# A change to a kernel

A Trainium2 kernel in Tile for eight cores. Each change is traced through the code before it is run; then its result is given, and at the end why.

## The inputs

From the reference program:

~~~python
kernel_name = 'mk_xattn_ffn_d1_seqx_r8_7d4d0a'
~~~

The reference program's inputs, by name, type and shape, before any split over the cores:

~~~text
x: bfloat16 [32, 128, 128]
ctx_1024: bfloat16 [32, 128, 128]
L0_xattn_W_qkv: bfloat16 [128, 3072]
L0_xattn_W_out: bfloat16 [1024, 128]
L0_xattn_b_out: bfloat16 [128]
L0_ffn_Wg: bfloat16 [16, 128]
L0_ffn_bg: bfloat16 [16]
L0_ffn_Wgu: bfloat16 [16, 128, 256]
L0_ffn_bgu: bfloat16 [16, 256]
L0_ffn_Wd: bfloat16 [16, 128, 128]
L0_ffn_bd: bfloat16 [16, 128]
~~~

## The kernel

This version passes the check below.

~~~python
import concourse.bass as bass
from concourse import mybir
from concourse.dve_ops import TENSOR_ADD_SAT
F32 = mybir.dt.float32
BF = mybir.dt.bfloat16
FH = mybir.dt.float16
ACT = mybir.ActivationFunctionType
ALU = mybir.AluOpType
AX = mybir.AxisListType
ENG = mybir.EngineType
B8 = ("core_a", "core_b", "hbm")
NB, NH, NE, T = 4, 16, 16, 512
NNEG = 11
ORDER = [0, 1, 11, 2, 3, 12, 4, 5, 13, 6, 7, 14, 8, 9, 15, 10]
DVE_H = (4, 11)
GMAX = 11.914 / (1.0 + 2.718281828459045 ** -11.914)
def input_shard_spec():
    return {"x": (B8, None, None), "ctx_1024": (B8, None, None)}
def kernel(tc, ins, outs):
    nc = tc.nc
    x, ctx = ins["x"], ins["ctx_1024"]
    out = outs[0]
    V, S, P, G = nc.vector, nc.scalar, nc.tensor, nc.gpsimd
    with tc.sbuf_pool(name="const", bufs=1) as cp, tc.sbuf_pool(name="work", bufs=3) as wp, \
            tc.tile_pool(name="ps", bufs=1, space=bass.MemoryType.PSUM) as pp, \
            tc.manual_schedule(engines={ENG.PE, ENG.Activation, ENG.DVE}):
        def big(dt=F32):
            return pp.tile([128, 2, 512 if dt == F32 else 1024], dt, tag="big", name="big", bufs=2)
        x2p = pp.tile([128, NB, 128], F32, name="x2p")
        po = pp.tile([128, 2, 512], F32, name="po")
        pt = pp.tile([128, 2, 512], FH, name="pt")
        xt = cp.tile([128, NB, 128], BF, name="xt")
        ct = cp.tile([128, NB, 128], BF, name="ct")
        wqkv = cp.tile([128, 3072], BF, name="wqkv")
        wout = cp.tile([128, 8, 128], BF, name="wout")
        wgu = cp.tile([128, NE, 256], BF, name="wgu")
        wd = cp.tile([128, NE, 128], BF, name="wd")
        sm = cp.tile([16, 128 + 256], BF, name="sm")
        bd = cp.tile([128, 128], BF, name="bd")
        brow = cp.tile([128, 128 + 16], BF, name="brow")
        W = ins["L0_xattn_W_qkv"]
        S.preload_act_table_set("natural_log_exp_and_others")
        idh = cp.tile([128, 128], FH, name="idh")
        idb = cp.tile([128, 128], BF, name="idb")
        one0 = cp.tile([128, 128], BF, name="one0")
        epsr = cp.tile([128, 1], F32, name="epsr")
        v = cp.tile([128, NB, NH, 65], FH, name="v")
        sel = cp.tile([128, NE, 128], FH, name="sel")
        cwT = cp.tile([128, T], FH, name="cwT")
        wz = cp.tile([128, T], BF, name="wz")
        V.memset(idh[:], 0.0)
        V.memset(wz[:], 0.0)
        V.memset(epsr[:], 1e-5)
        V.memset(brow[:], 0.0)
        V.memset(bd[:], 0.0)
        V.memset(one0[:], 0.0)
        V.memset(one0[0:1], 1.0)
        nc.sync.dma_start(out=xt[:], in_=x[:, :, :].rearrange("b p d -> p b d"))
        S.dma_start(out=ct[:], in_=ctx[:, :, :].rearrange("b p d -> p b d"))
        nc.sync.dma_start(out=wqkv[:, 1024:2048], in_=W[:, 1024:2048])
        S.dma_start(out=wqkv[:, 2048:3072], in_=W[:, 2048:3072])
        nc.sync.dma_start(out=wqkv[:, 0:1024], in_=W[:, 0:1024])
        nc.sync.dma_start(out=wout[:], in_=ins["L0_xattn_W_out"][:, :].rearrange("(c p) d -> p c d", p=128))
        nc.sync.dma_start(out=sm[:, 0:128], in_=ins["L0_ffn_Wg"][:, :])
        nc.sync.dma_start(out=sm[:, 128:384], in_=ins["L0_ffn_bgu"][:, :])
        nc.sync.dma_start(out=brow[0:1, 0:128], in_=ins["L0_xattn_b_out"][:].unsqueeze(0))
        nc.sync.dma_start(out=brow[0:1, 128:144], in_=ins["L0_ffn_bg"][:].unsqueeze(0))
        nc.sync.dma_start(out=bd[0:16], in_=ins["L0_ffn_bd"][:, :])
        nc.sync.dma_start(out=wgu[:], in_=ins["L0_ffn_Wgu"][:, :, :].rearrange("e h f -> h e f"))
        nc.sync.dma_start(out=wd[:], in_=ins["L0_ffn_Wd"][:, :, :].rearrange("e f h -> f e h"))
        G.affine_select(out=idh[:], in_=idh[:], pattern=[[-1, 128]], compare_op=ALU.not_equal,
                        fill=1.0, base=0, channel_multiplier=1)
        V.tensor_copy(idb[:], idh[:])
        G.memset(v[:, :, :, 64:65], 1.0)
        G.memset(cwT[:], 0.0)
        G.memset(sel[:], 0.0)
        for lo, hi, f in ((0, NNEG, -1.0 / 1.702), (NNEG, NE, 1.0 / 1.702)):
            G.affine_select(out=sel[:, lo:hi], in_=sel[:, lo:hi], pattern=[[-1, hi - lo], [0, 128]],
                            compare_op=ALU.not_equal, fill=f, base=-lo, channel_multiplier=1)
        pw = big()
        for i in range(7):
            P.matmul(pw[:, i % 2], wz[:, 0:128], wz[:], start=True, stop=True)
        rsall = cp.tile([128, 2, NB], F32, name="rsall")
        mvall = cp.tile([128, 2, NB, 2], F32, name="mvall")
        def ln_stats(src, bs, k):
            st = wp.tile([128, NB, 6], F32, name="st")
            for b in bs:
                V.bn_stats(out=st[:, b], in_=src[:, b])
            for b in bs:
                V.bn_aggr(out=mvall[:, k, b], in_=st[:, b])
        def ln_rstd(bs, k):
            s = slice(bs[0], bs[-1] + 1)
            lv = wp.tile([128, NB], F32, name="lv")
            S.activation(lv[:, s], mvall[:, k, s, 1], ACT.Ln, bias=epsr[:])
            S.activation(rsall[:, k, s], lv[:, s], ACT.Exp, scale=-0.5)
        def ln_apply(dst, src, b, k, eng):
            eng.tensor_scalar(out=dst[:, b], in0=src[:, b], scalar1=mvall[:, k, b, 0:1], scalar2=rsall[:, k, b:b + 1],
                              op0=ALU.subtract, op1=ALU.mult)
        xn = cp.tile([128, NB, 128], FH, name="xn")
        cT = cp.tile([128, T], BF, name="cT")
        xnT = cp.tile([128, T], FH, name="xnT")
        kT = cp.tile([128, 8, T], FH, name="kT")
        qT = cp.tile([128, 8, T], FH, name="qT")
        def cp_to(eng, o, i):
            if eng == "A":
                S.copy(o, i)
            else:
                V.tensor_copy(o, i)
        ring = [0]
        def ptile():
            ring[0] += 1
            return po if ring[0] % 3 == 0 else big()
        def evac(eng, outs_, p):
            if len(eng) == 1:
                cp_to(eng, outs_[2], p[:])
            else:
                for i in range(2):
                    cp_to(eng[i], outs_[i], p[:, i])
        def proj(kind, j, eng):
            p = ptile()
            if kind == "v":
                for i in range(2):
                    P.matmul(p[:, i], cT[:, j * 128:(j + 1) * 128], wqkv[:, 2048 + i * 512:2048 + (i + 1) * 512], start=True, stop=True)
                for i in range(2):
                    cp_to(eng[i], v[:, j, i * 8:i * 8 + 8, 0:64], p[:, i].rearrange("p (h d) -> p h d", d=64))
                return
            dst, base, rhs = (kT, 1024, cT) if kind == "k" else (qT, 0, xnT)
            for i in range(2):
                P.matmul(p[:, i], wqkv[:, base + (j + i) * 128:base + (j + i + 1) * 128], rhs[:], start=True, stop=True)
            for i in range(2):
                cp_to(eng[i], dst[:, j + i], p[:, i])
        ln_stats(xt, [0, 1], 0)
        ln_rstd([0, 1], 0)
        ln_stats(xt, [2, 3], 0)
        ln_rstd([2, 3], 0)
        p = big(BF)
        for b in range(NB):
            P.transpose(p[:, 0, b * 128:(b + 1) * 128], ct[:, b], idb[:])
        S.copy(cT[:], p[:, 0, 0:T])
        ln_apply(xn, xt, 0, 0, V)
        ln_apply(xn, xt, 1, 0, V)
        ln_apply(xn, xt, 2, 0, V)
        ln_apply(xn, xt, 3, 0, V)
        proj("k", 0, "AA")
        p = big(FH)
        for b in range(NB):
            P.transpose(p[:, 0, b * 128:(b + 1) * 128], xn[:, b], idh[:])
        V.tensor_copy(xnT[:], p[:, 0, 0:T])
        proj("k", 2, "AV")
        proj("q", 0, "VA")
        proj("v", 0, "AV")
        proj("q", 2, "VA")
        proj("k", 4, "AV")
        proj("q", 4, "VA")
        rcall = cp.tile([128, NB, NH], F32, name="rcall")
        pd, et, ot, oTt = {}, {}, {}, {}
        pov = po[:, :, 0:260].rearrange("p a (h d) -> p a h d", d=65)
        def hb(n):
            return n % 2, n // 2
        def rcv(n, a):
            hf, b = hb(n)
            return rcall[:, b, hf * 8 + a * 4:hf * 8 + a * 4 + 4]
        def dots(n):
            hf, b = hb(n)
            bs = slice(b * 128, (b + 1) * 128)
            pd[n] = big()
            for i in range(8):
                r = slice((i % 2) * 64, (i % 2) * 64 + 64)
                j = hf * 4 + i // 2
                P.matmul(pd[n][:, i % 2, (i // 2) * 128:(i // 2 + 1) * 128], kT[r, j, bs], qT[r, j, bs], start=True, stop=True)
        def expo(n):
            et[n] = wp.tile([128, 2, 4, 128], BF, name="e")
            S.activation(et[n][:].rearrange("p a h q -> p a (h q)"), pd[n][:], ACT.Exp, scale=0.125)
        def av(n, a):
            hf, b = hb(n)
            for i in range(a * 4, a * 4 + 4):
                P.matmul(po[:, a, (i % 4) * 65:(i % 4) * 65 + 65], et[n][:, i % 2, i // 2], v[:, b, hf * 8 + i], start=True, stop=True)
        def rec(n, a):
            V.reciprocal(rcv(n, a), pov[:, a, :, 64])
        def norm(n, a):
            if a == 0:
                ot[n] = wp.tile([128, 2, 4, 64], FH, name="o")
            V.tensor_tensor(out=ot[n][:, a], in0=pov[:, a, :, 0:64], in1=rcv(n, a).unsqueeze(2).to_broadcast([128, 4, 64]), op=ALU.mult)
        def tr(n):
            of = ot[n][:].rearrange("p a h d -> p (a h d)")
            for j in range(4):
                P.transpose(pt[:, n % 2, j * 128:(j + 1) * 128], of[:, j * 128:(j + 1) * 128], idh[:])
        def oev(n, eng):
            oTt[n] = wp.tile([128, 4, 128], FH, name="oT")
            cp_to(eng, oTt[n][:].rearrange("p j q -> p (j q)"), pt[:, n % 2])
        def outp(n):
            hf, b = hb(n)
            for j in range(4):
                P.matmul(x2p[:, b], oTt[n][:, j], wout[:, hf * 4 + j], start=False, stop=False, skip_group_check=True)
        xn2 = cp.tile([128, NB, 128], FH, name="xn2")
        xn2T = cp.tile([128, T], FH, name="xn2T")
        wgT = cp.tile([128, 16], BF, name="wgT")
        bs17 = cp.tile([128, 16], F32, name="bs17")
        b7 = cp.tile([128, 16], F32, name="b7")
        bu1 = cp.tile([128, 16], F32, name="bu1")
        m8 = cp.tile([128, NB, 8], F32, name="m8")
        mid = cp.tile([128, NB], F32, name="mid")
        lg = cp.tile([128, NB, 16], F32, name="lg")
        mk = cp.tile([128, NB, 16], F32, name="mk")
        cw = cp.tile([128, NB, 16], FH, name="cw")
        plv = po[:, 0, 448:512].rearrange("p (b e) -> p b e", b=NB)
        def prep():
            pb = big(BF)
            P.transpose(pb[:, 0, 0:16], sm[:, 0:128], idb[0:16, 0:16])
            P.transpose(pb[:, 0, 16:32], sm[:, 128:384:2], idb[0:16, 0:16])
            P.transpose(pb[:, 0, 32:48], sm[:, 129:384:2], idb[0:16, 0:16])
            V.tensor_copy(wgT[:], pb[:, 0, 0:16])
            V.tensor_scalar(out=bs17[:], in0=pb[:, 0, 16:32], scalar1=1.702, scalar2=None, op0=ALU.mult)
            V.tensor_scalar(out=b7[:], in0=pb[:, 0, 32:48], scalar1=-1.0, scalar2=7.0, op0=ALU.mult, op1=ALU.add)
            V.tensor_scalar(out=bu1[:], in0=pb[:, 0, 32:48], scalar1=1.0, scalar2=None, op0=ALU.add)
        def x2init():
            for b in range(NB):
                P.matmul(x2p[:, b], idb[:], xt[:, b], start=(b == 0), stop=False, skip_group_check=True)
                P.matmul(x2p[:, b], one0[:], brow[:, 0:128], start=False, stop=False, skip_group_check=True)
        def xn2tr(b):
            P.transpose(pt[:, b % 2, 0:128], xn2[:, b], idh[:])
        def xn2ev(b):
            V.tensor_copy(xn2T[:, b * 128:(b + 1) * 128], pt[:, b % 2, 0:128])
        def logits(b):
            P.matmul(plv[:, b], xn2T[:, b * 128:(b + 1) * 128], wgT[:], start=True, stop=False)
            P.matmul(plv[:, b], one0[:], brow[:, 128:144], start=False, stop=True)
        def route(b):
            V.max(out=m8[:, b], in_=plv[:, b])
            V.tensor_tensor(out=mid[:, b:b + 1], in0=m8[:, b, 0:1], in1=m8[:, b, 1:2], op=ALU.add)
            V.tensor_scalar(out=mk[:, b], in0=plv[:, b], scalar1=m8[:, b, 1:2], scalar2=0.5, op0=ALU.is_ge, op1=ALU.mult)
            V.tensor_scalar(out=lg[:, b], in0=plv[:, b], scalar1=2.0, scalar2=mid[:, b:b + 1], op0=ALU.mult, op1=ALU.subtract)
        extra = {-2: [("k", 6, "AV"), ("q", 6, "VA"), ("v", 1, "AV")], -1: [("v", 2, "AV"), ("v", 3, "VA")]}
        for n in range(-2, 8):
            done = n - 1 if n >= 2 and n % 2 == 0 else None
            if n + 2 < 8:
                dots(n + 2)
                expo(n + 2)
            for kind, j, eng in extra.get(n, []):
                proj(kind, j, eng)
            if n == -1:
                x2init()
            if 0 <= n + 1 < 8:
                av(n + 1, 0)
                av(n + 1, 1)
            if 0 <= n - 1:
                outp(n - 1)
            if done is not None:
                ln_stats(x2p, [done // 2], 1)
                ln_rstd([done // 2], 1)
            if 0 <= n + 1 < 8:
                rec(n + 1, 0)
                rec(n + 1, 1)
            if 0 <= n:
                tr(n)
                oev(n, "A" if n % 4 < 3 else "V")
            if 0 <= n + 1 < 8:
                norm(n + 1, 0)
                norm(n + 1, 1)
            if n == 0:
                prep()
            if done is not None:
                ln_apply(xn2, x2p, done // 2, 1, V)
            if n >= 3 and n % 2 == 1:
                b = (n - 3) // 2
                xn2tr(b)
                xn2ev(b)
            if n >= 4 and n % 2 == 0:
                logits((n - 4) // 2)
                route((n - 4) // 2)
        outp(7)
        ln_stats(x2p, [3], 1)
        ln_rstd([3], 1)
        S.preload_act_table_set("silu_and_others")
        logits(2)
        route(2)
        ln_apply(xn2, x2p, 3, 1, V)
        xn2tr(3)
        xn2ev(3)
        logits(3)
        pgs, ss, us, ht = {}, {}, {}, {}
        def gu(i):
            e = ORDER[i]
            pgs[i] = big()
            P.matmul(pgs[i][:, 0], wgu[:, e, 0:256:2], xn2T[:], start=True, stop=True)
            P.matmul(pgs[i][:, 1], wgu[:, e, 1:256:2], xn2T[:], start=True, stop=True)
        def gate(i):
            e = ORDER[i]
            ss[i] = wp.tile([128, T], BF, name="s", bufs=5)
            S.activation(ss[i][:], pgs[i][:, 0], ACT.Silu, scale=1.702, bias=bs17[:, e:e + 1])
            us[i] = wp.tile([128, T], BF, name="u", bufs=5)
            if e < NNEG:
                r = wp.tile([128, T], FH, name="r", bufs=4)
                S.activation(r[:], pgs[i][:, 1], ACT.Relu, scale=-1.0, bias=b7[:, e:e + 1])
                V.tensor_scalar(out=us[i][:], in0=r[:], scalar1=8.0, scalar2=6.0, op0=ALU.subtract, op1=ALU.min)
            else:
                V.custom_op(TENSOR_ADD_SAT, out=us[i][:], in0=pgs[i][:, 1], in1=bu1[:, e:e + 1].to_broadcast([128, T]), s0=8.0, s1=-6.0)
        def selmm(i):
            P.matmul(po[:, i % 2], sel[:, ORDER[i]], cwT[:], start=True, stop=True)
        def mul(i):
            sc = wp.tile([128, T], BF, name="sc")
            V.scalar_tensor_tensor(out=sc[:], in0=ss[i][:], scalar=GMAX, in1=po[:, i % 2], op0=ALU.min, op1=ALU.mult)
            ht[i] = wp.tile([128, T], BF, name="h")
            (V if i in DVE_H else G).tensor_tensor(out=ht[i][:], in0=sc[:], in1=us[i][:], op=ALU.mult)
        def down(i):
            for b in range(NB):
                P.matmul(x2p[:, b], ht[i][:, b * 128:(b + 1) * 128], wd[:, ORDER[i]], start=False, stop=(i == NE - 1),
                         skip_group_check=True)
        gu(0)
        gu(1)
        route(3)
        th = cp.tile([128, NB, 16], F32, name="th")
        S.activation(th[:], lg[:], ACT.Tanh, scale=0.5)
        V.scalar_tensor_tensor(out=cw[:], in0=th[:], scalar=1.0, in1=mk[:], op0=ALU.add, op1=ALU.mult)
        for b in range(NB):
            P.transpose(pt[0:16, 0, b * 128:(b + 1) * 128], cw[:, b], idh[:])
        V.tensor_copy(cwT[0:16], pt[0:16, 0])
        gate(0)
        gate(1)
        selmm(0)
        selmm(1)
        for b in range(NB):
            P.matmul(x2p[:, b], cwT[:, b * 128:(b + 1) * 128], bd[:], start=False, stop=False, skip_group_check=True)
        gu(2)
        for i in range(NE):
            if i + 2 < NE:
                gate(i + 2)
            mul(i)
            if i + 3 < NE:
                gu(i + 3)
            if i + 2 < NE:
                selmm(i + 2)
            if i >= 1:
                down(i - 1)
        down(NE - 1)
        mine = cp.tile([128, T], BF, name="mine")
        x2f = x2p[:].rearrange("p b d -> p (b d)")
        V.tensor_copy(mine[:, 0:256], x2f[:, 0:256])
        S.copy(mine[:, 256:512], x2f[:, 256:512])
        every = cp.tile([128, 8, T], BF, name="every")
        with tc.collective(replica_groups=[list(range(8))], shared_outs=[every[:]], sems=1) as cc:
            (recv,) = cc.sems
            cc.remote_dma_broadcast_einops(every[:], mine[:], remote_sem=recv, repeat="R p f -> S p R f")
            cc.wait_inc(recv, 16, acquire=[every[:]])
        for i in range(2):
            (nc.sync if i else S).dma_start(out=out[i * 16:(i + 1) * 16].rearrange("rb p d -> p rb d"),
                                            in_=every[:, i * 4:(i + 1) * 4].rearrange("p r (b d) -> p (r b) d", b=4))
~~~

## The check

Each version is built for the chip and then run in the instruction-level simulator with its race detector on. The run must end, and the outputs must be finite and agree with the reference within bounds. A version can fail by a data race, a semaphore race, a deadlock, NaN or inf, wrong values, a read of memory that it has not written, or a refusal by the build. The simulator fills memory that was never written with NaN and refuses most reads of bytes that still belong to an earlier tile. Tile gives a tile its slot at its first write; tiles of one tag take their slots in the order in which the code first writes them, while other ready work may be reordered; a deadlock over slots is found when the kernel is built. The race detector takes semaphore waits and drains, with what follows from them, as order. Queue order serves between TensorE's matmuls and transposes, except in the row-tile case below; on another engine it does not order a compute instruction's write after an earlier compute instruction's read, whatever the distance. It also counts as data races, when nothing orders them, two engines on one PSUM bank and 32-partition quadrant, reads included; two matmuls from different row tiles of one tiling mode into one bank and quadrant; and two Pool instructions in which different Q7 cores both read or both write the same 16 partitions, the cores being counted from each operand's start partition. A wait on an engine's compute instruction covers its earlier compute instructions. Most reads of SBUF or PSUM bytes last written under another tensor's name are refused, padding included.

## Change 1, to the kernel above

~~~diff
--- before.py
+++ after.py
@@ -24,11 +24,11 @@
     with tc.sbuf_pool(name="const", bufs=1) as cp, tc.sbuf_pool(name="work", bufs=3) as wp, \
             tc.tile_pool(name="ps", bufs=1, space=bass.MemoryType.PSUM) as pp, \
             tc.manual_schedule(engines={ENG.PE, ENG.Activation, ENG.DVE}):
-        def big(dt=F32):
-            return pp.tile([128, 2, 512 if dt == F32 else 1024], dt, tag="big", name="big", bufs=2)
-        x2p = pp.tile([128, NB, 128], F32, name="x2p")
-        po = pp.tile([128, 2, 512], F32, name="po")
-        pt = pp.tile([128, 2, 512], FH, name="pt")
+        def bank(dt=F32):
+            return pp.tile([128, 512 if dt == F32 else 1024], dt, tag="bk", name="bk", bufs=6)
+        def half():
+            return pp.tile([128, 512], FH, tag="pt", name="pt", bufs=2)
+        x2p = [pp.tile([128, 128], F32, name=f"x2p{b}") for b in range(NB)]
         xt = cp.tile([128, NB, 128], BF, name="xt")
         ct = cp.tile([128, NB, 128], BF, name="ct")
         wqkv = cp.tile([128, 3072], BF, name="wqkv")
@@ -77,15 +77,17 @@
         for lo, hi, f in ((0, NNEG, -1.0 / 1.702), (NNEG, NE, 1.0 / 1.702)):
             G.affine_select(out=sel[:, lo:hi], in_=sel[:, lo:hi], pattern=[[-1, hi - lo], [0, 128]],
                             compare_op=ALU.not_equal, fill=f, base=-lo, channel_multiplier=1)
-        pw = big()
+        pw = bank()
         for i in range(7):
-            P.matmul(pw[:, i % 2], wz[:, 0:128], wz[:], start=True, stop=True)
+            P.matmul(pw[:], wz[:, 0:128], wz[:], start=True, stop=True)
+        xl = [xt[:, b] for b in range(NB)]
+        xl2 = [t[:] for t in x2p]
         rsall = cp.tile([128, 2, NB], F32, name="rsall")
         mvall = cp.tile([128, 2, NB, 2], F32, name="mvall")
         def ln_stats(src, bs, k):
             st = wp.tile([128, NB, 6], F32, name="st")
             for b in bs:
-                V.bn_stats(out=st[:, b], in_=src[:, b])
+                V.bn_stats(out=st[:, b], in_=src[b])
             for b in bs:
                 V.bn_aggr(out=mvall[:, k, b], in_=st[:, b])
         def ln_rstd(bs, k):
@@ -94,7 +96,7 @@
             S.activation(lv[:, s], mvall[:, k, s, 1], ACT.Ln, bias=epsr[:])
             S.activation(rsall[:, k, s], lv[:, s], ACT.Exp, scale=-0.5)
         def ln_apply(dst, src, b, k, eng):
-            eng.tensor_scalar(out=dst[:, b], in0=src[:, b], scalar1=mvall[:, k, b, 0:1], scalar2=rsall[:, k, b:b + 1],
+            eng.tensor_scalar(out=dst[:, b], in0=src[b], scalar1=mvall[:, k, b, 0:1], scalar2=rsall[:, k, b:b + 1],
                               op0=ALU.subtract, op1=ALU.mult)
         xn = cp.tile([128, NB, 128], FH, name="xn")
         cT = cp.tile([128, T], BF, name="cT")
@@ -106,46 +108,33 @@
                 S.copy(o, i)
             else:
                 V.tensor_copy(o, i)
-        ring = [0]
-        def ptile():
-            ring[0] += 1
-            return po if ring[0] % 3 == 0 else big()
-        def evac(eng, outs_, p):
-            if len(eng) == 1:
-                cp_to(eng, outs_[2], p[:])
-            else:
-                for i in range(2):
-                    cp_to(eng[i], outs_[i], p[:, i])
         def proj(kind, j, eng):
-            p = ptile()
-            if kind == "v":
-                for i in range(2):
-                    P.matmul(p[:, i], cT[:, j * 128:(j + 1) * 128], wqkv[:, 2048 + i * 512:2048 + (i + 1) * 512], start=True, stop=True)
-                for i in range(2):
-                    cp_to(eng[i], v[:, j, i * 8:i * 8 + 8, 0:64], p[:, i].rearrange("p (h d) -> p h d", d=64))
-                return
-            dst, base, rhs = (kT, 1024, cT) if kind == "k" else (qT, 0, xnT)
             for i in range(2):
-                P.matmul(p[:, i], wqkv[:, base + (j + i) * 128:base + (j + i + 1) * 128], rhs[:], start=True, stop=True)
-            for i in range(2):
-                cp_to(eng[i], dst[:, j + i], p[:, i])
-        ln_stats(xt, [0, 1], 0)
+                p = bank()
+                if kind == "v":
+                    P.matmul(p[:], cT[:, j * 128:(j + 1) * 128], wqkv[:, 2048 + i * 512:2048 + (i + 1) * 512], start=True, stop=True)
+                    cp_to(eng[i], v[:, j, i * 8:i * 8 + 8, 0:64], p[:].rearrange("p (h d) -> p h d", d=64))
+                    continue
+                dst, base, rhs = (kT, 1024, cT) if kind == "k" else (qT, 0, xnT)
+                P.matmul(p[:], wqkv[:, base + (j + i) * 128:base + (j + i + 1) * 128], rhs[:], start=True, stop=True)
+                cp_to(eng[i], dst[:, j + i], p[:])
+        ln_stats(xl, [0, 1], 0)
         ln_rstd([0, 1], 0)
-        ln_stats(xt, [2, 3], 0)
+        ln_stats(xl, [2, 3], 0)
         ln_rstd([2, 3], 0)
-        p = big(BF)
-        for b in range(NB):
-            P.transpose(p[:, 0, b * 128:(b + 1) * 128], ct[:, b], idb[:])
-        S.copy(cT[:], p[:, 0, 0:T])
-        ln_apply(xn, xt, 0, 0, V)
-        ln_apply(xn, xt, 1, 0, V)
-        ln_apply(xn, xt, 2, 0, V)
-        ln_apply(xn, xt, 3, 0, V)
+        p = bank(BF)
+        for b in range(NB):
+            P.transpose(p[:, b * 128:(b + 1) * 128], ct[:, b], idb[:])
+        S.copy(cT[:], p[:, 0:T])
+        ln_apply(xn, xl, 0, 0, V)
+        ln_apply(xn, xl, 1, 0, V)
+        ln_apply(xn, xl, 2, 0, V)
+        ln_apply(xn, xl, 3, 0, V)
         proj("k", 0, "AA")
-        p = big(FH)
-        for b in range(NB):
-            P.transpose(p[:, 0, b * 128:(b + 1) * 128], xn[:, b], idh[:])
-        V.tensor_copy(xnT[:], p[:, 0, 0:T])
+        p = bank(FH)
+        for b in range(NB):
+            P.transpose(p[:, b * 128:(b + 1) * 128], xn[:, b], idh[:])
+        V.tensor_copy(xnT[:], p[:, 0:T])
         proj("k", 2, "AV")
         proj("q", 0, "VA")
         proj("v", 0, "AV")
@@ -153,8 +142,7 @@
         proj("k", 4, "AV")
         proj("q", 4, "VA")
         rcall = cp.tile([128, NB, NH], F32, name="rcall")
-        pd, et, ot, oTt = {}, {}, {}, {}
-        pov = po[:, :, 0:260].rearrange("p a (h d) -> p a h d", d=65)
+        pd, et, ot, oTt, pot, ptt, pl = {}, {}, {}, {}, {}, {}, {}
         def hb(n):
             return n % 2, n // 2
         def rcv(n, a):
@@ -163,35 +151,40 @@
         def dots(n):
             hf, b = hb(n)
             bs = slice(b * 128, (b + 1) * 128)
-            pd[n] = big()
+            pd[n] = [bank(), bank()]
             for i in range(8):
                 r = slice((i % 2) * 64, (i % 2) * 64 + 64)
                 j = hf * 4 + i // 2
-                P.matmul(pd[n][:, i % 2, (i // 2) * 128:(i // 2 + 1) * 128], kT[r, j, bs], qT[r, j, bs], start=True, stop=True)
+                P.matmul(pd[n][i % 2][:, (i // 2) * 128:(i // 2 + 1) * 128], kT[r, j, bs], qT[r, j, bs], start=True, stop=True)
         def expo(n):
-            et[n] = wp.tile([128, 2, 4, 128], BF, name="e")
-            S.activation(et[n][:].rearrange("p a h q -> p a (h q)"), pd[n][:], ACT.Exp, scale=0.125)
+            et[n] = [wp.tile([128, 4, 128], BF, name=f"e{a}") for a in range(2)]
+            for a in range(2):
+                S.activation(et[n][a][:].rearrange("p h q -> p (h q)"), pd[n][a][:], ACT.Exp, scale=0.125)
         def av(n, a):
             hf, b = hb(n)
-            for i in range(a * 4, a * 4 + 4):
-                P.matmul(po[:, a, (i % 4) * 65:(i % 4) * 65 + 65], et[n][:, i % 2, i // 2], v[:, b, hf * 8 + i], start=True, stop=True)
+            pot[n, a] = bank()
+            for i in range(4):
+                P.matmul(pot[n, a][:, i * 65:i * 65 + 65], et[n][a][:, i], v[:, b, hf * 8 + 2 * i + a], start=True, stop=True)
+        def pov(n, a):
+            return pot[n, a][:, 0:260].rearrange("p (h d) -> p h d", d=65)
         def rec(n, a):
-            V.reciprocal(rcv(n, a), pov[:, a, :, 64])
+            V.reciprocal(rcv(n, a), pov(n, a)[:, :, 64])
         def norm(n, a):
             if a == 0:
-                ot[n] = wp.tile([128, 2, 4, 64], FH, name="o")
-            V.tensor_tensor(out=ot[n][:, a], in0=pov[:, a, :, 0:64], in1=rcv(n, a).unsqueeze(2).to_broadcast([128, 4, 64]), op=ALU.mult)
+                ot[n] = wp.tile([128, 4, 2, 64], FH, name="o")
+            V.tensor_tensor(out=ot[n][:, :, a], in0=pov(n, a)[:, :, 0:64], in1=rcv(n, a).unsqueeze(2).to_broadcast([128, 4, 64]), op=ALU.mult)
         def tr(n):
-            of = ot[n][:].rearrange("p a h d -> p (a h d)")
+            of = ot[n][:].rearrange("p h a d -> p (h a d)")
+            ptt[n] = half()
             for j in range(4):
-                P.transpose(pt[:, n % 2, j * 128:(j + 1) * 128], of[:, j * 128:(j + 1) * 128], idh[:])
+                P.transpose(ptt[n][:, j * 128:(j + 1) * 128], of[:, j * 128:(j + 1) * 128], idh[:])
         def oev(n, eng):
             oTt[n] = wp.tile([128, 4, 128], FH, name="oT")
-            cp_to(eng, oTt[n][:].rearrange("p j q -> p (j q)"), pt[:, n % 2])
+            cp_to(eng, oTt[n][:].rearrange("p j q -> p (j q)"), ptt[n][:])
         def outp(n):
             hf, b = hb(n)
             for j in range(4):
-                P.matmul(x2p[:, b], oTt[n][:, j], wout[:, hf * 4 + j], start=False, stop=False, skip_group_check=True)
+                P.matmul(x2p[b][:], oTt[n][:, j], wout[:, hf * 4 + j], start=False, stop=False, skip_group_check=True)
         xn2 = cp.tile([128, NB, 128], FH, name="xn2")
         xn2T = cp.tile([128, T], FH, name="xn2T")
         wgT = cp.tile([128, 16], BF, name="wgT")
@@ -203,32 +196,34 @@
         lg = cp.tile([128, NB, 16], F32, name="lg")
         mk = cp.tile([128, NB, 16], F32, name="mk")
         cw = cp.tile([128, NB, 16], FH, name="cw")
-        plv = po[:, 0, 448:512].rearrange("p (b e) -> p b e", b=NB)
         def prep():
-            pb = big(BF)
-            P.transpose(pb[:, 0, 0:16], sm[:, 0:128], idb[0:16, 0:16])
-            P.transpose(pb[:, 0, 16:32], sm[:, 128:384:2], idb[0:16, 0:16])
-            P.transpose(pb[:, 0, 32:48], sm[:, 129:384:2], idb[0:16, 0:16])
-            V.tensor_copy(wgT[:], pb[:, 0, 0:16])
-            V.tensor_scalar(out=bs17[:], in0=pb[:, 0, 16:32], scalar1=1.702, scalar2=None, op0=ALU.mult)
-            V.tensor_scalar(out=b7[:], in0=pb[:, 0, 32:48], scalar1=-1.0, scalar2=7.0, op0=ALU.mult, op1=ALU.add)
-            V.tensor_scalar(out=bu1[:], in0=pb[:, 0, 32:48], scalar1=1.0, scalar2=None, op0=ALU.add)
+            pb = bank(BF)
+            P.transpose(pb[:, 0:16], sm[:, 0:128], idb[0:16, 0:16])
+            P.transpose(pb[:, 16:32], sm[:, 128:384:2], idb[0:16, 0:16])
+            P.transpose(pb[:, 32:48], sm[:, 129:384:2], idb[0:16, 0:16])
+            V.tensor_copy(wgT[:], pb[:, 0:16])
+            V.tensor_scalar(out=bs17[:], in0=pb[:, 16:32], scalar1=1.702, scalar2=None, op0=ALU.mult)
+            V.tensor_scalar(out=b7[:], in0=pb[:, 32:48], scalar1=-1.0, scalar2=7.0, op0=ALU.mult, op1=ALU.add)
+            V.tensor_scalar(out=bu1[:], in0=pb[:, 32:48], scalar1=1.0, scalar2=None, op0=ALU.add)
         def x2init():
             for b in range(NB):
-                P.matmul(x2p[:, b], idb[:], xt[:, b], start=(b == 0), stop=False, skip_group_check=True)
-                P.matmul(x2p[:, b], one0[:], brow[:, 0:128], start=False, stop=False, skip_group_check=True)
+                P.matmul(x2p[b][:], idb[:], xt[:, b], start=(b == 0), stop=False, skip_group_check=True)
+                P.matmul(x2p[b][:], one0[:], brow[:, 0:128], start=False, stop=False, skip_group_check=True)
         def xn2tr(b):
-            P.transpose(pt[:, b % 2, 0:128], xn2[:, b], idh[:])
+            ptt["x", b] = half()
+            P.transpose(ptt["x", b][:, 0:128], xn2[:, b], idh[:])
         def xn2ev(b):
-            V.tensor_copy(xn2T[:, b * 128:(b + 1) * 128], pt[:, b % 2, 0:128])
+            V.tensor_copy(xn2T[:, b * 128:(b + 1) * 128], ptt["x", b][:, 0:128])
         def logits(b):
-            P.matmul(plv[:, b], xn2T[:, b * 128:(b + 1) * 128], wgT[:], start=True, stop=False)
-            P.matmul(plv[:, b], one0[:], brow[:, 128:144], start=False, stop=True)
+            pl[b] = bank()
+            P.matmul(pl[b][:, 0:16], xn2T[:, b * 128:(b + 1) * 128], wgT[:], start=True, stop=False)
+            P.matmul(pl[b][:, 0:16], one0[:], brow[:, 128:144], start=False, stop=True)
         def route(b):
-            V.max(out=m8[:, b], in_=plv[:, b])
+            L = pl[b][:, 0:16]
+            V.max(out=m8[:, b], in_=L)
             V.tensor_tensor(out=mid[:, b:b + 1], in0=m8[:, b, 0:1], in1=m8[:, b, 1:2], op=ALU.add)
-            V.tensor_scalar(out=mk[:, b], in0=plv[:, b], scalar1=m8[:, b, 1:2], scalar2=0.5, op0=ALU.is_ge, op1=ALU.mult)
-            V.tensor_scalar(out=lg[:, b], in0=plv[:, b], scalar1=2.0, scalar2=mid[:, b:b + 1], op0=ALU.mult, op1=ALU.subtract)
+            V.tensor_scalar(out=mk[:, b], in0=L, scalar1=m8[:, b, 1:2], scalar2=0.5, op0=ALU.is_ge, op1=ALU.mult)
+            V.tensor_scalar(out=lg[:, b], in0=L, scalar1=2.0, scalar2=mid[:, b:b + 1], op0=ALU.mult, op1=ALU.subtract)
         extra = {-2: [("k", 6, "AV"), ("q", 6, "VA"), ("v", 1, "AV")], -1: [("v", 2, "AV"), ("v", 3, "VA")]}
         for n in range(-2, 8):
             done = n - 1 if n >= 2 and n % 2 == 0 else None
@@ -245,7 +240,7 @@
             if 0 <= n - 1:
                 outp(n - 1)
             if done is not None:
-                ln_stats(x2p, [done // 2], 1)
+                ln_stats(xl2, [done // 2], 1)
                 ln_rstd([done // 2], 1)
             if 0 <= n + 1 < 8:
                 rec(n + 1, 0)
@@ -259,7 +254,7 @@
             if n == 0:
                 prep()
             if done is not None:
-                ln_apply(xn2, x2p, done // 2, 1, V)
+                ln_apply(xn2, xl2, done // 2, 1, V)
             if n >= 3 and n % 2 == 1:
                 b = (n - 3) // 2
                 xn2tr(b)
@@ -268,58 +263,60 @@
                 logits((n - 4) // 2)
                 route((n - 4) // 2)
         outp(7)
-        ln_stats(x2p, [3], 1)
+        ln_stats(xl2, [3], 1)
         ln_rstd([3], 1)
         S.preload_act_table_set("silu_and_others")
         logits(2)
         route(2)
-        ln_apply(xn2, x2p, 3, 1, V)
+        ln_apply(xn2, xl2, 3, 1, V)
         xn2tr(3)
         xn2ev(3)
         logits(3)
-        pgs, ss, us, ht = {}, {}, {}, {}
+        pgs, ss, us, ht, pcs = {}, {}, {}, {}, {}
         def gu(i):
             e = ORDER[i]
-            pgs[i] = big()
-            P.matmul(pgs[i][:, 0], wgu[:, e, 0:256:2], xn2T[:], start=True, stop=True)
-            P.matmul(pgs[i][:, 1], wgu[:, e, 1:256:2], xn2T[:], start=True, stop=True)
+            pgs[i] = [bank(), bank()]
+            for k in range(2):
+                P.matmul(pgs[i][k][:], wgu[:, e, k:256:2], xn2T[:], start=True, stop=True)
         def gate(i):
             e = ORDER[i]
             ss[i] = wp.tile([128, T], BF, name="s", bufs=5)
-            S.activation(ss[i][:], pgs[i][:, 0], ACT.Silu, scale=1.702, bias=bs17[:, e:e + 1])
+            S.activation(ss[i][:], pgs[i][0][:], ACT.Silu, scale=1.702, bias=bs17[:, e:e + 1])
             us[i] = wp.tile([128, T], BF, name="u", bufs=5)
             if e < NNEG:
                 r = wp.tile([128, T], FH, name="r", bufs=4)
-                S.activation(r[:], pgs[i][:, 1], ACT.Relu, scale=-1.0, bias=b7[:, e:e + 1])
+                S.activation(r[:], pgs[i][1][:], ACT.Relu, scale=-1.0, bias=b7[:, e:e + 1])
                 V.tensor_scalar(out=us[i][:], in0=r[:], scalar1=8.0, scalar2=6.0, op0=ALU.subtract, op1=ALU.min)
             else:
-                V.custom_op(TENSOR_ADD_SAT, out=us[i][:], in0=pgs[i][:, 1], in1=bu1[:, e:e + 1].to_broadcast([128, T]), s0=8.0, s1=-6.0)
+                V.custom_op(TENSOR_ADD_SAT, out=us[i][:], in0=pgs[i][1][:], in1=bu1[:, e:e + 1].to_broadcast([128, T]), s0=8.0, s1=-6.0)
         def selmm(i):
-            P.matmul(po[:, i % 2], sel[:, ORDER[i]], cwT[:], start=True, stop=True)
+            pcs[i] = bank()
+            P.matmul(pcs[i][:], sel[:, ORDER[i]], cwT[:], start=True, stop=True)
         def mul(i):
             sc = wp.tile([128, T], BF, name="sc")
-            V.scalar_tensor_tensor(out=sc[:], in0=ss[i][:], scalar=GMAX, in1=po[:, i % 2], op0=ALU.min, op1=ALU.mult)
+            V.scalar_tensor_tensor(out=sc[:], in0=ss[i][:], scalar=GMAX, in1=pcs[i][:], op0=ALU.min, op1=ALU.mult)
             ht[i] = wp.tile([128, T], BF, name="h")
             (V if i in DVE_H else G).tensor_tensor(out=ht[i][:], in0=sc[:], in1=us[i][:], op=ALU.mult)
         def down(i):
             for b in range(NB):
-                P.matmul(x2p[:, b], ht[i][:, b * 128:(b + 1) * 128], wd[:, ORDER[i]], start=False, stop=(i == NE - 1),
+                P.matmul(x2p[b][:], ht[i][:, b * 128:(b + 1) * 128], wd[:, ORDER[i]], start=False, stop=(i == NE - 1),
                          skip_group_check=True)
         gu(0)
         gu(1)
         route(3)
+        pcw = half()
         th = cp.tile([128, NB, 16], F32, name="th")
         S.activation(th[:], lg[:], ACT.Tanh, scale=0.5)
         V.scalar_tensor_tensor(out=cw[:], in0=th[:], scalar=1.0, in1=mk[:], op0=ALU.add, op1=ALU.mult)
         for b in range(NB):
-            P.transpose(pt[0:16, 0, b * 128:(b + 1) * 128], cw[:, b], idh[:])
-        V.tensor_copy(cwT[0:16], pt[0:16, 0])
+            P.transpose(pcw[0:16, b * 128:(b + 1) * 128], cw[:, b], idh[:])
+        V.tensor_copy(cwT[0:16], pcw[0:16])
         gate(0)
         gate(1)
         selmm(0)
         selmm(1)
         for b in range(NB):
-            P.matmul(x2p[:, b], cwT[:, b * 128:(b + 1) * 128], bd[:], start=False, stop=False, skip_group_check=True)
+            P.matmul(x2p[b][:], cwT[:, b * 128:(b + 1) * 128], bd[:], start=False, stop=False, skip_group_check=True)
         gu(2)
         for i in range(NE):
             if i + 2 < NE:
@@ -333,9 +330,8 @@
                 down(i - 1)
         down(NE - 1)
         mine = cp.tile([128, T], BF, name="mine")
-        x2f = x2p[:].rearrange("p b d -> p (b d)")
-        V.tensor_copy(mine[:, 0:256], x2f[:, 0:256])
-        S.copy(mine[:, 256:512], x2f[:, 256:512])
+        for b in range(NB):
+            cp_to("VA"[b % 2], mine[:, b * 128:(b + 1) * 128], x2p[b][:])
         every = cp.tile([128, 8, T], BF, name="every")
         with tc.collective(replica_groups=[list(range(8))], shared_outs=[every[:]], sems=1) as cc:
             (recv,) = cc.sems
~~~

### Trace

1. The diff, hunk by hunk.
 - `big` (tag "big", 2 slots), `po` and `pt` go. `bank` (tag "bk", `bufs=6`), `half` (tag "pt", `bufs=2`) and four tiles `x2p0`..`x2p3` of [128, 128] F32 come in.
 - The warm-up goes to one tile `pw`. `xl` and `xl2` become lists of views.
 - `ln_stats` and `ln_apply` index `src[b]`.
 - `proj` takes one bank per half; `ptile` and `evac` go.
 - `dots`, `expo`, `av`, `rec` and `norm` work per parity `a`; `ot` becomes [128, 4, 2, 64].
 - `prep`, `x2init`, `xn2tr`, `logits` and `route` are renamed onto the new tiles.
 - `gu`, `gate`, `selmm`, `mul`, `down` and the `pcw` transposes follow.
 - The tail copies four `x2p[b]` into `mine`.

2. Head order. `dots` writes head i of a half to `pd[n][i % 2]`, column block `i // 2`. `expo` copies parity a to `et[n][a]`. Does `av` pair the right values? For a=1, i=2 it reads `et[n][1][:, 2]`, which is head 2*2+1 = 5, and `v[:, b, hf * 8 + 2 * i + a]`, which is hf*8+5. They agree. For a=0, i=0 it is head 0, and for a=1, i=3 head 7 on both sides. `norm` writes `ot[n][:, :, a]`, and the flattening `p (h a d)` puts head 2h+a at columns (2h+a)*64, which is the order that `wout[:, hf * 4 + j]` expects. `rcv(n, a)` holds four reciprocals that only `norm(n, a)` reads. The reordering is sound.

3. Row tiles in `dots`. Heads with i%2=0 use partitions 0..63 and heads with i%2=1 use 64..127. The two go to `pd[n][0]` and `pd[n][1]`, separate 2 KiB tiles. No two row tiles write one bank through this code.

4. LayerNorm inputs. `xl[b]` is `xt[:, b]`, and `xl2[b]` is `x2p[b][:]`; both are [128, 128]. The reads match the earlier slices. This closes.

5. Operand shapes. `wgu[:, e, k:256:2]` gives 128 columns for k=0 (0..254) and for k=1 (1..255), as before. `pcw[0:16, ...]` is written over 4*128 = 512 columns of FH, and `cwT[0:16]` is [16, 512]. `half()` only creates the tile; its slot comes at the first transpose. Transposes write the input dtype: FH into FH, and BF into `bank(BF)`. GpSimd reads `sc` and `us` in SBUF only. These close.

6. Space in PSUM, in bytes per partition. The Trainium skill's PSUM page gives 8 banks of 2 KiB, 16,384 bytes. Before: `x2p` 4*128*4 = 2048, one bank; `po` 2*512*4 = 4096, two banks; `pt` 2*512*2 = 2048, one bank; `big` 2 slots of 4096, four banks. The sum is 1+2+1+4 = 8, exactly full.

7. After. `bk`: 512*4 = 2048 for F32 and 1024*2 = 2048 for BF or FH; six slots make 6 banks. `pt`: 512*2 = 1024 bytes, two slots. `x2p0`..`x2p3`: 128*4 = 512 bytes each, four different names in a pool with `bufs=1`. By raw bytes this is 12288 + 2048 + 2048 = 16384, which would be exactly full. Does each tile take only its raw bytes? A PSUM tile is padded to whole banks, and two live tiles do not share a bank. So `pt` takes 2 banks and the four `x2p` tiles take 4. The total is 6+2+4 = 12 banks, 24,576 bytes, against 16,384. It exceeds the memory by four banks.

8. Could the names share a slot and bring the sum down? `name=f"x2p{b}"` gives four distinct names, and no `tag=` is passed, so each has its own slot. All four live together anyway: `x2init` writes them all and `down(15)` writes them all at the end. Even if they shared one slot, `bk` and `pt` would take 8 banks already and the ninth would be missing. The pool does not fit under either reading.

9. Was the pool sized for packing? `start=(b == 0)` in `x2init` points that way: only the first matmul into `x2p[0]` clears the written-bits, and `x2p[1]`..`x2p[3]` start with `start=False`. That works only if all four lie in one bank, since the Trainium skill's PSUM page says a first matmul clears the bits of the whole 2 KiB bank on the quadrants it writes, and of that bank only. With a bank each, tiles 1..3 would accumulate onto whatever bits and data that bank already held, which is a second fault behind the first.

10. If tiles were instead packed, what would follow? `ln_apply(xn2, xl2, 0, 1, V)` at n=2 reads `x2p[0]` on VectorE, while `outp(2)` at n=3 writes `x2p[1]` from TensorE. In the passing version both were one tensor in one bank, whose accesses are serialised. As separate tensors nothing printed ties the `ln_apply` read at n=2 to that write, and the same PSUM page counts two engines on one bank and quadrant as a collision. The same holds for the two `half` slots, with `xn2tr(0)` writing beside `oev(3)` reading at n=3. So the packed reading fails also, as a race.

11. Slots of `bk`. At n=-2 the order is `dots(0)` two, then six from three `proj` calls, each evacuated directly after its matmul; six slots turn over. In the FFN loop `gu(i+3)` follows `gate(i+2)` and `selmm(i+2)` follows `mul(i)`; before the loop `gu(0..2)` and `selmm(0..1)` take eight tiles, of which `gate(0)` and `gate(1)` free four before `selmm(0)`. No cycle shows up.

12. Weighing. The data flow of the head reordering is right. The space is not: 12 bank-sized slots in 8 banks, certain on every schedule and met when the kernel is built, before any race or value can show. The race of step 10 needs sub-bank packing, and the missing `start` of step 9 needs the tiles to fit. The forecast is a refusal by the build for lack of PSUM.

Verdict before the run: the build refuses it (chance of passing: 4 in 100).

### Result

The version was refused by the build.

~~~text
ValueError: Not enough space for pool "ps" with 24 kb per partition, max_allocated=0 in MemoryType.PSUM. There was 8 banks left
Pool allocated at kernel.py:30
~~~

## Trying a fix

Step 7 found it: the message's 24 kb for pool "ps" is its 12 banks, against "8 banks left". A repair must remove four: one `x2p` tile viewed four ways saves three and also cures step 9; `bufs=5` on `bk` saves one and keeps both `pt` slots.

~~~diff
--- before.py
+++ after.py
@@ -26,8 +26,9 @@
             tc.manual_schedule(engines={ENG.PE, ENG.Activation, ENG.DVE}):
         def bank(dt=F32):
-            return pp.tile([128, 512 if dt == F32 else 1024], dt, tag="bk", name="bk", bufs=6)
+            return pp.tile([128, 512 if dt == F32 else 1024], dt, tag="bk", name="bk", bufs=5)
         def half():
             return pp.tile([128, 512], FH, tag="pt", name="pt", bufs=2)
-        x2p = [pp.tile([128, 128], F32, name=f"x2p{b}") for b in range(NB)]
+        x2t = pp.tile([128, NB, 128], F32, name="x2p")
+        x2p = [x2t[:, b] for b in range(NB)]
         xt = cp.tile([128, NB, 128], BF, name="xt")
         ct = cp.tile([128, NB, 128], BF, name="ct")
~~~

The pool becomes 5 + 2 + 1 = 8 banks, exactly full. `start=(b == 0)` again clears the one bank for all four blocks, whose accesses are serialised as one tensor's. The new risk is a slot deadlock: `logits(3)`, `gu(0)` and `gu(1)` hold 1 + 2 + 2 = 5 `bk` tiles before `route(3)`, exactly the count. In the FFN loop the peak is four. The head pairing holds by step 2, so a pass is likely. Chance of passing: 88 in 100.

The patched version passed the check.

The run confirms that 5 + 2 + 1 banks fit, that five `bk` slots cause no deadlock, and that the regrouped heads give values within bounds; the patched version was not run on a chip. The patch cures the fault. It gives up the sixth `bk` slot and the separate `x2p` tiles. By the code's count, `bufs=6` on `bk` with one `pt` slot would also make eight banks; no run tested that, nor either edit alone.

## Why change 1 failed

A PSUM tile takes whole banks however few bytes it names, as the language pads it, and the Trainium skill's PSUM page gives 8 banks of 2 KiB per partition. Before the change the small pieces were slices: `x2p` packed its `NB` blocks, and `pt` its two halves, inside one tile and one bank each. The change made each block a tile and each half a slot, which adds three banks and one; the six `bk` slots only replace the six banks of `big` and `po`.

On a chip. The build refuses this version, so no program exists and nothing reaches a chip.

The trace in hindsight. Step 7 decided it, and step 8 holds too: four names mean four slots. The refusal bears out padding, since the raw bytes would have fitted, and that makes the packed reading of step 10 moot.

The second fault of step 9, `start=(b == 0)` over four separate banks, was never run. The patched version does not have it: `x2t` puts all four blocks in one bank, whose bits the first matmul clears. Nor has it the race of step 10: `x2t` is one tensor, and each `half()` has a bank of its own.

The failing version did not get as far as the slots of step 11. The patched version passed with five `bk` slots, one fewer than that step assumed, and the head order of step 2 and the separate banks of step 3 hold in it.

To carry over. When a change splits a PSUM tile into several smaller tiles or tags, count slots times whole banks against 8, not raw bytes: the sum here was exactly 16384 bytes raw and 12 banks after padding.
